# A change to a kernel

A Trainium2 kernel in raw Bass. Each change is traced through the code before it is run; then its result is given, and at the end why.

## The inputs

From the reference program:

~~~python
kernel_name = 'mk_gps_d1_gnn_r8_2ac593'
~~~

The reference program's inputs, by name, type and shape:

~~~text
x: float32 [1250, 512]
src: int32 [21250]
dst: int32 [21250]
L0_gnn_W1: float32 [512, 512]
L0_gnn_b1: float32 [512]
L0_gnn_W2: float32 [512, 512]
L0_gnn_b2: float32 [512]
L0_mix_Wq: float32 [512, 512]
L0_mix_Wkv: float32 [1024, 512]
L0_ffn_ln_scale: float32 [512]
L0_ffn_ln_bias: float32 [512]
L0_ffn_shared_in_w: float32 [2048, 512]
L0_ffn_shared_out_w: float32 [512, 1024]
L0_ffn_shared_out_b: float32 [512]
L0_ffn_expert_in_w: float32 [2048, 512]
L0_ffn_expert_out_weight: float32 [8, 512, 1024]
L0_ffn_expert_out_bias: float32 [8, 512]
L0_ffn_group_gate_w: float32 [2, 512]
L0_ffn_expert_gate_w: float32 [8, 512]
L0_ffn_group_bias: float32 [2]
L0_ffn_expert_bias: float32 [8]
~~~

## The kernel

This version passes the check below. Parts that the changes do not touch are left out, as marked.

~~~python
from contextlib import ExitStack
import numpy as np
import concourse.bass as bass
from concourse import mybir
F32 = mybir.dt.float32
F16 = mybir.dt.float16
I32 = mybir.dt.int32
U32 = mybir.dt.uint32
ALU = mybir.AluOpType
ACT = mybir.ActivationFunctionType
AX = mybir.AxisListType
N_NODES, D, HEADS, HID = 1250, 512, 8, 1024
N_EDGES = 21250
P = 125
T = N_NODES // P
KB = D // 128
HB = HID // 128
EXPERTS, GROUPS, PER_GROUP = 8, 2, 4
GATES = GROUPS + EXPERTS
CHUNKS = N_EDGES // P
HALF = CHUNKS // 2
COLS = [(0, 417), (417, 417), (834, 416)]
WIDE = 3 * 417
UNIT = 2048
MAX_TILES = (2 * N_NODES + EXPERTS * 127) // 128
# ... lines 26 to 35 stand in the diff
S_G = 2.0 ** -4
S_H = 2.0 ** 4
LN_EPS = 1e-5
ATT_EPS = 1e-6
IN_RANGE = "the tables of the chunk search stay within the chunks"
CO_SHIFT = 4096
class Region:
    def __init__(self, nc, start, size):
        self.nc, self.at, self.end = nc, start, start + size
    def put(self, name, shape, dt):
        size = int(np.prod(shape[1:])) * (2 if dt == F16 else 4)
        t = self.nc.alloc_sbuf_tensor_at(name, list(shape), dt, offset=self.at, align_bytes=4)
        self.at += (size + 3) // 4 * 4
        assert self.at <= self.end, (name, self.at, self.end)
        return t
def gps_layer(nc, d, out, hid_dram):
    with ExitStack() as ctx:
        base = (nc.sbuf_base + 31) // 32 * 32
# ... lines 54 to 56 left out
        def slots(first, n=1):
            return region(base + first * slot_bytes, n * slot_bytes)
        top = base + 16 * slot_bytes
        r_x = region(top, T * D * 4)
        r_stage = region(r_x.end, 2 * UNIT * 4)
        r_f = region(r_stage.end, T * D * 4)
        r_g = region(r_f.end, 20000)
        small = region(r_g.end, nc.sbuf_usable_end - r_g.end)
        wslots = slots(0, 16).put("wslots", [128, 16, 2, UNIT], F16)
        x_sb = r_x.put("x_sb", [P, T, D], F32)
        stage = r_stage.put("stage", [128, 2, UNIT], F32)
        def again(r):
            return region(r.end - size_of[r], size_of[r])
        size_of = {r_f: T * D * 4, r_g: 20000}
        xn = r_f.put("xn", [P, 2, T, D], F16)
        xnT = r_g.put("xnT", [128, 2, KB, N_NODES], F16)
# ... lines 73 to 83 stand in the diff
        dsti = r.put("dsti", [P, CHUNKS], I32)
        srcf = r.put("srcf", [P, CHUNKS + 2], F32)
        dstf = r.put("dstf", [P, CHUNKS + 2], F32)
        dst2 = r.put("dst2", [HALF, 2, P], I32)
        diag = r.put("diag", [HALF, 4, HALF], F16)
        mnmx = r.put("mnmx", [HALF, 4], F32)
        rngf = r.put("rngf", [T, 4, CHUNKS], F32)
        cup = r.put("cup", [T, 2, CHUNKS], F32)
# ... lines 92 to 107 stand in the diff
        rbuf = region(*spare).put("rbuf", [128, 2, 417], F32)
        adjT = region(r_q.end - 424, 3 * slot_bytes + 424).put("adjT", [P, T, N_NODES], F16)
        fT = again(r_f).put("fT", [128, 2, KB, N_NODES], F16)
        r = again(r_g)
        z2 = r.put("z2", [P, 2, D], F32)
        ft = r.put("ft", [128, 2, KB, P], F32)
        hot_p = r.put("hot_p", [P, 2 * T, 128], F16)
        hot_j = r.put("hot_j", [P, 2 * T, 4, JW], F16)
        lg = r.put("lg", [P, T, GATES], F32)
        identf = r.put("identf", [128, 128], F32)
        r = region(*spare)
        cntT = r.put("cntT", [EXPERTS + 1, N_NODES], F16)
        mask16 = r.put("mask16", [P, T, EXPERTS], F16)
# ... lines 121 to 141 stand in the diff
        y = r.put("y", [128, 2, D], F32)
        pad0 = r.put("pad0", [128, D], F32)
        heT = again(r_g).put("heT", [128, 2, 2, HB, 128], F16)
        ident = small.put("ident", [128, 128], F16)
        tri = small.put("tri", [128, 128], F16)
        ones = small.put("ones", [128, 128], F16)
        onesf = small.put("onesf", [128, 2], F32)
        b1 = small.put("b1", [128, KB], F32)
        b1s = small.put("b1s", [128, KB], F32)
        lnp = small.put("lnp", [128, 2, KB], F32)
        lns = small.put("lns", [128, 2, KB], F32)
        gw = small.put("gw", [128, KB, GATES], F32)
        gb = small.put("gb", [P, GATES], F32)
# ... lines 155 to 158 left out
        ve = small.put("ve", [P, 2, 1], F32)
        sd = small.put("sd", [P, 2, 1], F32)
# ... lines 161 to 165 left out
        bias9 = small.put("bias9", [EXPERTS + 1, 2, D], F16)
# ... lines 167 to 172 left out
        ps = ctx.enter_context(nc.psum_tensor("ps", [128, 8, 512], F32))
        ps16 = ps[:, :, :].bitcast(F16)
        def sem(name):
            return ctx.enter_context(nc.semaphore(name))
        edge_in, x_in, small_in, stage_in = sem("edge_in"), sem("x_in"), sem("small_in"), sem("stage_in")
        b2_in, hid_out, acc_out, pad_out = sem("b2_in"), sem("hid_out"), sem("acc_out"), sem("pad_out")
        const_ok, const2_ok = sem("const_ok"), sem("const2_ok")
        w_hi, w_lo = sem("w_hi"), sem("w_lo")
# ... lines 181 to 187 left out
        ln_bn, ln_mv, ln_ve, ln_sd, ln_r, z_ok = (
            sem("ln_bn"), sem("ln_mv"), sem("ln_ve"), sem("ln_sd"), sem("ln_r"), sem("z_ok"))
# ... lines 190 to 198 left out
        f1_ps, g_act, g_lo = sem("f1_ps"), sem("g_act"), sem("g_lo")
        w2_ps, x1_done, zt_ps, ft_act, f_hi, f_lo, gate_ps, lg_done = (
            sem("w2_ps"), sem("x1_done"), sem("zt_ps"), sem("ft_act"), sem("f_hi"), sem("f_lo"),
            sem("gate_ps"), sem("lg_done"))
        ei_ps, ei_sil, ei_mul, ei_hi, ei_lo = (
            sem("ei_ps"), sem("ei_sil"), sem("ei_mul"), sem("ei_hi"), sem("ei_lo"))
# ... lines 205 to 218 left out
        def tiles(eng, step, peeled=1):
            for i in range(peeled):
                step(i)
            with eng.Fori(peeled, T // 2) as i:
                step(i)
        def later(i, b, n=1):
            return not isinstance(i, int) or 2 * i + b >= n
        @block.sync
        def _(sp):
# ... lines 228 to 231 left out
            sp.dma_start(x_sb[0:112, :, :], xv[0:112]).then_inc(x_in, 16)
            sp.dma_start(x_sb[112:P, :, :], xv[112:P]).then_inc(x_in, 16)
# ... lines 234 to 237 left out
            sp.dma_start(gw[:, :, :], d["gate_w"]).then_inc(small_in, 16)
            sp.dma_start(gb[:, :], d["gate_b"].broadcast_to((P, GATES))).then_inc(small_in, 16)
            sp.dma_start(bias_in[0:EXPERTS, :], d["expert_b"]).then_inc(small_in, 16)
            sp.dma_start(bias_in[EXPERTS:EXPERTS + 1, :], d["shared_b"]).then_inc(small_in, 16)
# ... lines 242 to 250 left out
        def _(pool):
# ... lines 252 to 254 left out
            pool.affine_select(out=ident[:, :], in_=ident[:, :], compare_op=ALU.not_equal, fill=1.0,
                               base=0, pattern=[[-1, 128]], channel_multiplier=1).then_inc(const_ok, 1)
            pool.affine_select(out=tri[:, :], in_=ones[:, :], compare_op=ALU.is_gt, fill=0.0,
                               base=0, pattern=[[1, 128]], channel_multiplier=-1).then_inc(const_ok, 1)
            exact = {"allow_small_or_imprecise_dtypes": True}
            pool.iota(cup[:, 0, :], [[1, CHUNKS]], base=1, channel_multiplier=0, **exact).then_inc(const_ok, 1)
            pool.iota(cup[:, 1, :], [[-1, CHUNKS]], base=CHUNKS, channel_multiplier=0, **exact).then_inc(const_ok, 1)
            pool.iota(even[:, :], [[2, HALF]], base=0, channel_multiplier=0, **exact).then_inc(const_ok, 1)
            pool.iota(tlo[:, :], [[P, 2]], base=0, channel_multiplier=P, **exact).then_inc(const_ok, 1)
            pool.iota(iota[:, :], [[1, WIDE + 1]], base=0, channel_multiplier=0, **exact).then_inc(const_ok, 1)
            pool.iota(node_id[:, :], [[P, T]], base=0, channel_multiplier=1, **exact).then_inc(const_ok, 1)
            pool.memset(onesf[:, :], 1.0).then_inc(const_ok, 1)
            pool.iota(pad_row[:, :], [[1, 1]], base=N_NODES, channel_multiplier=1, **exact).then_inc(const_ok, 1)
            pool.memset(srcf[:, CHUNKS:], -1.0).then_inc(const_ok, 1)
            pool.memset(dstf[:, CHUNKS:], -1.0).then_inc(const_ok, 1)
            def ln_low(i):
                for b in range(2):
# ... lines 272 to 274 left out
                    pool.tensor_tensor(xn[:, 1, t, :], z1[:, b, :], xn[:, 0, t, :], ALU.subtract)\
                        .then_inc(xn_lo, 1)
            tiles(pool, ln_low)
            pool.wait_ge(b2_in, 16)
            def add_att(i):
                for b in range(2):
                    t = 2 * i + b
                    pool.tensor_tensor(x_sb[:, t, :], x_sb[:, t, :], b2b[:, :], ALU.add).then_inc(att_added, 1)
                    pool.wait_ge(att_added, 2 * t + 1)
                    pool.wait_ge(o_done, t + 1)
                    pool.sem_inc(passed, 1)
# ... lines 286 to 294 stand in the diff
                        n = 2 * (2 * i + b) + j
                        pool.wait_ge(ei_hi, n + 1)
# ... lines 297 to 302 stand in the diff
                        n = 3 * m2 + c
                        pool.wait_ge(si_hi, 6 * u + n + 1)
                        pool.tensor_tensor(hsl[:, 2 * u + m2, at:at + w], h32_s[:, n % 2, 0:w],
                                           hsh[:, 2 * u + m2, at:at + w], ALU.subtract).then_inc(si_lo, 1)
            pool.wait_ge(slots_ok, 1)
            with pool.Fori(0, 4) as u:
# ... lines 309 to 311 left out
            pool.wait_ge(hid_out, 16 * T)
            pool.wait_ge(slots_ok, 1)
            def fetch(i, b):
                j = 2 * i + b
                pool.tensor_copy(gcur[:, b:b + 1], gidx[:, bass.ds(j, 1)]).then_inc(idx_ok, 1)
                pool.wait_ge(idx_ok, j + 1)
                pool.sem_inc(passed, 1)
                pool.indirect_dma_start(
                    out=got[:, b, :], out_offset=None, in_=hid_dram[:, :],
                    in_offset=bass.IndirectOffsetOnAxis(ap=gcur[:, b:b + 1], axis=0)).then_inc(got_ok[b], 16)
            def put(i, b):
                j = 2 * i + b
                pool.tensor_copy(scur[:, b:b + 1], sidx[:, bass.ds(j, 1)]).then_inc(idx2_ok, 1)
                pool.wait_ge(idx2_ok, j + 1)
                pool.wait_ge(y_ok, j + 1)
                if later(i, b):
                    pool.wait_ge(added, 16 * j)
                pool.sem_inc(passed, 1)
                pool.indirect_dma_start(
                    out=out[:, :], out_offset=bass.IndirectOffsetOnAxis(ap=scur[:, b:b + 1], axis=0),
                    in_=y[:, b, :], in_offset=None, compute_op=ALU.add).then_inc(added, 16)
# ... lines 333 to 350 left out
        def _(act):
            def split_hi(u, slot, half=None):
                half = u % 2 if half is None else half
                act.wait_ge(stage_in, 16 * (u + 1))
                act.activation(wslots[:, slot, 0, :], stage[:, half, :], ACT.Copy, scale=S_W).then_inc(w_hi, 1)
            act.wait_ge(edge_in, 48)
            act.activation(dstf[:, 0:CHUNKS], dsti[:, :], ACT.Copy).then_inc(edges_f, 1)
            act.activation(srcf[:, 0:CHUNKS], srci[:, :], ACT.Copy).then_inc(edges_f, 1)
            act.wait_ge(small_in, n_small)
            act.activation(bias9[:, 0, :], bias_in[:, :], ACT.Copy, scale=S_W).then_inc(bias_hi, 1)
            act.activation(b1s[:, :], b1[:, :], ACT.Copy, scale=S_G).then_inc(par_ok, 1)
            act.activation(lns[:, :, :], lnp[:, :, :], ACT.Copy, scale=S_F).then_inc(par_ok, 1)
            def turn_out(t):
# ... lines 364 to 366 left out
                act.activation(o, v, ACT.Copy).then_inc(adj_out, 1)
            act.wait_ge(tab_ok, 1)
            split_hi(U_WK, SLOT_WK)
            def count_rows(i):
                for b in range(2):
                    t = 2 * i + b
                    act.wait_ge(ln_ve, t + 1)
                    act.activation(sd[:, b, :], ve[:, b, :], ACT.Sqrt).then_inc(ln_sd, 1)
# ... lines 375 to 379 left out
                    act.activation(a_row[:, b, 0:WIDE].rearrange("p (c w) -> p c w", c=3),
                                   ps[0:P, 3 * b:3 * b + 3, 0:417], ACT.Copy).then_inc(a_copied, 1)
# ... lines 382 to 384 left out
                    act.activation(xn[:, 0, t, :], z1[:, b, :], ACT.Copy).then_inc(xn_hi, 1)
# ... lines 386 to 393 left out
            def xcol(t):
                act.wait_ge(xcol_ps, t + 1)
                act.activation(xnT[:, :, :, bass.ds(t * P, P)],
                               ps[:, 6:8, 0:4 * P].rearrange("p a (k n) -> p a k n", k=KB),
                               ACT.Copy).then_inc(xcol_out, 1)
            act.wait_ge(bias_lo, 1)
            xcol(0)
            def keys(i, last=False):
                for b in range(2):
# ... lines 403 to 409 left out
                    act.activation(ebuf[0:P, b, :], ps[0:P, 2 * b, :], ACT.Relu,
                                   scale=-1 / (S_X * S_W)).then_inc(k_neg, 1)
                    act.activation(kbuf[:, b, :], ps[0:P, 2 * b, :], ACT.Relu, scale=1 / (S_X * S_W))
                    act.wait_ge(k_neg, t + 1)
                    act.activation(ebuf[0:P, b, :], ebuf[0:P, b, :], ACT.Exp, scale=-1.0).then_inc(k_act, 1)
# ... lines 415 to 419 left out
            def queries(i):
                for m2 in range(2):
                    for c, (at, w) in enumerate(COLS):
# ... lines 423 to 427 left out
                        act.activation(ebuf[:, n % 2, 0:w], ps[:, bank, 0:w], ACT.Relu,
                                       scale=-1 / (S_X * S_W)).then_inc(q_neg, 1)
                        act.activation(qT[:, 2 * i + m2, at:at + w], ps[:, bank, 0:w], ACT.Relu,
                                       scale=1 / (S_X * S_W))
                        act.wait_ge(q_neg, 6 * i + n + 1)
                        act.activation(ebuf[:, n % 2, 0:w], ebuf[:, n % 2, 0:w], ACT.Exp,
                                       scale=-1.0).then_inc(q_act, 1)
# ... lines 435 to 437 left out
            act.dma_start(b2b[:, :], d["b2"].broadcast_to((P, D))).then_inc(b2_in, 16)
            def sums(i):
                for m2 in range(2):
                    act.wait_ge(n_ps, 2 * i + m2 + 1)
                    for c, (at, w) in enumerate(COLS):
                        bank = [4, 5, 6, 7, 0, 1][3 * m2 + c]
                        act.activation(h1T[:, 0, 2 * i + m2, at:at + w], ps[:, bank, 0:w], ACT.Copy,
                                       scale=S_G / S_X).then_inc(n_hi, 1)
# ... lines 446 to 449 left out
            for u in range(4):
                split_hi(U_SIN + u, SLOT_SIN + u)
            act.wait_ge(par_ok, 2)
            def hidden(i):
                for m2 in range(2):
                    m = 2 * i + m2
                    for c, (at, w) in enumerate(COLS):
                        n = 3 * m2 + c
                        act.wait_ge(f1_ps, 6 * i + n + 1)
                        if not isinstance(i, int) or i or n >= 2:
                            act.wait_ge(g_lo, 6 * i + n - 1)
                        act.activation(rbuf[:, n % 2, 0:w], ps[:, 2 + n, 0:w], ACT.Relu,
                                       scale=1 / S_W, bias=b1s[:, m:m + 1])
                        act.activation(r1T[:, 0, m, at:at + w], ps[:, 2 + n, 0:w], ACT.Relu,
                                       scale=1 / S_W, bias=b1s[:, m:m + 1]).then_inc(g_act, 1)
            hidden(0)
# ... lines 466 to 516 stand in the diff
            act.wait_ge(slots_ok, 1)
            act.wait_ge(eid_ok, 1)
            def sin(u, first):
                split_hi(U_EXP + 2 + u, 2 + u)
                for m2 in range(2):
                    for c, (at, w) in enumerate(COLS):
# ... lines 523 to 526 left out
                        act.activation(sil_s[:, n % 2, 0:w], ps[:, 2 * c, 0:w], ACT.Silu,
                                       scale=1 / (S_F * S_W)).then_inc(si_sil, 1)
                        act.wait_ge(si_mul, 6 * u + n + 1)
                        act.activation(hsh[:, 2 * u + m2, at:at + w], h32_s[:, n % 2, 0:w], ACT.Copy)\
                            .then_inc(si_hi, 1)
            sin(0, True)
            with act.Fori(1, 4) as u:
                sin(u, False)
            act.wait_ge(cnt_ps, 1)
            for g, n in ((0, 4), (1, 4), (2, 2)):
                act.activation(cntT[0:EXPERTS, g * 500:g * 500 + n * P], ps[0:EXPERTS, [6, 7, 0][g], 0:n * P],
                               ACT.Copy, scale=S_H).then_inc(cnt_ok, 1)
            act.wait_ge(pad_ok, 1)
            act.dma_start(out[N_NODES:N_NODES + 128, :], pad0[:, :]).then_inc(pad_out, 16)
            for u in range(4):
                split_hi(U_EXP + 6 + u, 6 + u)
            def sout(i):
                for b in range(2):
                    t = 2 * i + b
                    act.wait_ge(so_done, t + 1)
                    act.dma_start(out[bass.ds(t * P, P), :], acc[:, b, :]).then_inc(acc_out, 16)
            with act.Fori(0, T // 2) as i:
                sout(i)
            act.wait_ge(acc_out, 16 * T)
            def turned_hi(i, b):
                j = 2 * i + b
                act.wait_ge(tr_ps, j + 1)
                if later(i, b, 2):
                    act.wait_ge(ex_ps, j - 1)
                act.activation(heT[:, b, 0, :, :], ps16[:, 4 + 2 * b, :].rearrange("p (h n) -> p h n", h=HB),
                               ACT.Copy).then_inc(ht_hi, 1)
            def weighted(i, b):
                j = 2 * i + b
                act.wait_ge(ex_ps, j + 1)
                if later(i, b, 2):
                    act.wait_ge(added, 16 * (j - 1))
                act.activation(y[:, b, :], ps[:, b, :], ACT.Copy, scale=wsl[:, bass.ds(j, 1)]).then_inc(y_ok, 1)
            def routed(i, units):
                for b in range(2):
                    turned_hi(i, 1) if b == 0 else turned_hi(i + 1, 0)
                    if units:
                        split_hi(2 * i + (U_LATE + b), 2 * i + (SLOT_LATE + b), (U_LATE + b) % 2)
# ... lines 569 to 571 left out
            with act.Fori(1, LATE // 2) as i:
                routed(i, True)
            with act.Fori(LATE // 2, MAX_TILES // 2) as i:
# ... lines 575 to 577 left out
        def _(dve):
# ... lines 579 to 583 left out
            def split_lo(u, slot, half=None):
                half = u % 2 if half is None else half
                dve.wait_ge(w_hi, u + 1)
                dve.scalar_tensor_tensor(out=wslots[:, slot, 1, :], in0=stage[:, half, :], scalar=S_W,
                                         in1=wslots[:, slot, 0, :], op0=ALU.mult, op1=ALU.subtract)\
                   .then_inc(w_lo, 1)
            def stats(n, b, src, scale, add):
# ... lines 591 to 596 left out
                dve.tensor_scalar(ve[:, b, :], mv[:, b, 1:2], scale, add, ALU.mult, ALU.add).then_inc(ln_ve, 1)
            def normalise(n, b, src, dst, scale):
                dve.wait_ge(ln_sd, n + 1)
                dve.reciprocal(rst[:, b, 0:1], sd[:, b, :]).then_inc(ln_r, 1)
                dve.wait_ge(ln_r, 4 * n + 1)
                dve.tensor_scalar(rst[:, b, 1:2], ve[:, b, :], rst[:, b, 0:1], rst[:, b, 0:1],
                                  ALU.mult, ALU.mult).then_inc(ln_r, 1)
                dve.wait_ge(ln_r, 4 * n + 2)
                dve.tensor_scalar(rst[:, b, 2:3], rst[:, b, 1:2], -0.5, 1.5, ALU.mult, ALU.add).then_inc(ln_r, 1)
                dve.wait_ge(ln_r, 4 * n + 3)
                dve.tensor_scalar(rst[:, b, 3:4], rst[:, b, 2:3], rst[:, b, 0:1], scale,
                                  ALU.mult, ALU.mult).then_inc(ln_r, 1)
                dve.wait_ge(ln_r, 4 * n + 4)
                dve.tensor_scalar(dst, src, mv[:, b, 0:1], rst[:, b, 3:4],
                                  ALU.subtract, ALU.mult).then_inc(z_ok, 1)
# ... lines 612 to 676 left out
            dve.scalar_tensor_tensor(out=bias9[:, 1, :], in0=bias_in[:, :], scalar=S_W, in1=bias9[:, 0, :],
                                     op0=ALU.mult, op1=ALU.subtract).then_inc(bias_lo, 1)
# ... lines 679 to 700 left out
            for h, lo in ((0, 0), (1, 64)):
                rows = slice(lo, lo + 64)
                dve.tensor_scalar(kvd[rows, :, lo:lo + 64],
                                  ps[rows, 4, :].rearrange("p (a c) -> p a c", a=KB)[:, :, lo:lo + 64],
                                  float(N_NODES), None, ALU.mult)
                ins = dve.tensor_copy(kvd[rows, :, 128 + h:129 + h],
                                      ps[rows, 5, 0:8].rearrange("p (a c) -> p a c", a=KB)[:, :, 0:1])
            ins.then_inc(kvd_ok, 1)
            dve.wait_ge(q_done, 12)
            def attend(i):
                for b in range(2):
# ... lines 712 to 719 left out
                    if later(i, b, 2):
# ... lines 721 to 729 left out
            tiles(dve, attend)
            for m in range(KB):
                for c, (at, w) in enumerate(COLS):
                    bank = [4, 5, 6, 7, 0, 1][3 * (m % 2) + c]
                    dve.wait_ge(n_hi, 3 * m + c + 1)
                    dve.scalar_tensor_tensor(out=h1T[:, 1, m, at:at + w], in0=ps[:, bank, 0:w], scalar=S_G / S_X,
                                             in1=h1T[:, 0, m, at:at + w], op0=ALU.mult, op1=ALU.subtract)\
                       .then_inc(n_lo, 1)
            for u in range(4):
                split_lo(U_SIN + u, SLOT_SIN + u)
            for m in range(KB):
                for c, (at, w) in enumerate(COLS):
                    n = 3 * m + c
                    dve.wait_ge(g_act, n + 1)
                    dve.tensor_tensor(r1T[:, 1, m, at:at + w], rbuf[:, n % 2, 0:w], r1T[:, 0, m, at:at + w],
                                      ALU.subtract).then_inc(g_lo, 1)
            for u in range(2):
                split_lo(U_SOUT + u, SLOT_SOUT + u)
# ... lines 748 to 793 stand in the diff
                return rt[:, k, :, 0:n]
            def wide(ap, n):
                return ap.broadcast_to((P, T, n))
            pg = PER_GROUP
            in1st, in2nd, best = rt[:, 0, :, 0:1], rt[:, 0, :, 1:2], rt[:, 0, :, 2:3]
            second, total, inv = rt[:, 0, :, 3:4], rt[:, 0, :, 4:5], rt[:, 0, :, 5:6]
            c1, c2 = rt[:, 0, :, 6:7], rt[:, 0, :, 7:8]
            link(dve.tensor_tensor(in2nd, lg[:, :, 1:2], lg[:, :, 0:1], ALU.is_gt))
            link(dve.tensor_scalar(in1st, in2nd, -1.0, 1.0, ALU.mult, ALU.add))
            link(dve.tensor_tensor(plane(3, pg), lg[:, :, 2:2 + pg], wide(in1st, pg), ALU.mult))
            link(dve.tensor_tensor(plane(4, pg), lg[:, :, 2 + pg:2 + 2 * pg], wide(in2nd, pg), ALU.mult))
            link(dve.tensor_tensor(plane(3, pg), plane(3, pg), plane(4, pg), ALU.add))
            link(dve.tensor_reduce(best, plane(3, pg), AX.X, ALU.max))
            dve.tensor_tensor(plane(1, pg), plane(3, pg), wide(best, pg), ALU.subtract).then_inc(sel_ok, 1)
            link(dve.tensor_scalar(rt[:, 5, 0, 0:pg], iop[0:P, 0:pg], -1.0, float(pg), ALU.mult, ALU.add))
# ... lines 809 to 836 left out
            dve.memset(cntT[:, :], S_H)
            link(dve.tensor_scalar(thr[:, :], iop[0:P, 0:JW + 1], 128.0, None, ALU.mult))
            dve.nop().then_inc(const2_ok, 1)
            dve.wait_ge(rank_ps, 1)
            taken = rt[:, 7, :, :].rearrange("p t e -> p (t e)").rearrange("p (e k) -> p e k", e=EXPERTS)
            link(dve.tensor_tensor(
                taken, ps[0:P, 6, 128:136].rearrange("p (e k) -> p e k", k=1).broadcast_to((P, EXPERTS, T)),
                thr[:, 0:T].rearrange("p (e k) -> p e k", e=1).broadcast_to((P, EXPERTS, T)), ALU.is_gt))
# ... lines 845 to 853 left out
            link(dve.tensor_tensor(
                hits, rt[0:1, 8, 2:3, 1:EXPERTS].broadcast_to((1, JW, EXPERTS - 1)),
                iop[0:1, 0:JW].rearrange("p (j e) -> p j e", e=1).broadcast_to((1, JW, EXPERTS - 1)), ALU.is_le))
# ... lines 857 to 859 left out
            link(dve.tensor_tensor(plane(6), ps[0:P, 6, 0:T * EXPERTS].rearrange("p (t e) -> p t e", t=T),
                                   rt[:, 8, 4:5, :].broadcast_to((P, T, EXPERTS)), ALU.add))
# ... lines 862 to 871 left out
            dve.tensor_tensor(hot_p[:, :, :],
                              iop[0:P, :].rearrange("p (n j) -> p n j", n=1).broadcast_to((P, 2 * T, 128)),
                              p_f.rearrange("p (n j) -> p n j", j=1).broadcast_to((P, 2 * T, 128)), ALU.is_equal)
            link(dve.tensor_tensor(hot_j[:, :, 3, :], ge16[:, :, 0:JW], ge16[:, :, 1:], ALU.subtract))
# ... lines 876 to 878 left out
            link(dve.tensor_tensor(lo_f, tk[:, 4, :], c16[:, :], ALU.subtract))
            def spread(ap):
                return ap.rearrange("p (n j) -> p n j", j=1).broadcast_to((P, 2 * T, JW))
            for k in range(2):
                half = slice(k * T, (k + 1) * T)
                dve.tensor_tensor(hot_j[:, half, 0, :], hot_j[:, half, 3, :],
# ... lines 885 to 890 left out
            link(dve.tensor_scalar(wsl[:, :], wlo_s, 1 / (S_H * S_W), None, ALU.mult))
            link(dve.scalar_tensor_tensor(out=wsl[:, :], in0=whi_s, scalar=1 / (S_H * S_W), in1=wsl[:, :],
# ... lines 893 to 896 left out
            def sin(u, first):
                split_lo(U_EXP + 2 + u, 2 + u)
                for m2 in range(2):
                    for c, (at, w) in enumerate(COLS):
                        n = 3 * m2 + c
                        dve.wait_ge(si_sil, 6 * u + n + 1)
                        if not first or n >= 2:
                            dve.wait_ge(si_lo, 6 * u + n - 1)
                        dve.scalar_tensor_tensor(out=h32_s[:, n % 2, 0:w], in0=ps[:, 2 * c + 1, 0:w],
                                                 scalar=S_H / (S_F * S_W), in1=sil_s[:, n % 2, 0:w],
                                                 op0=ALU.mult, op1=ALU.mult).then_inc(si_mul, 1)
            sin(0, True)
            with dve.Fori(1, 4) as u:
                sin(u, False)
            for u in range(4):
                split_lo(U_EXP + 6 + u, 6 + u)
            dve.wait_ge(si_lo, 24)
            def sout(i):
                for b in range(2):
                    t = 2 * i + b
                    dve.wait_ge(so_ps, t + 1)
                    if later(i, b):
                        dve.wait_ge(acc_out, 16 * t)
                    dve.scalar_tensor_tensor(out=acc[:, b, :], in0=ps[0:P, 6 + b, :], scalar=1 / (S_H * S_W),
                                             in1=x_sb[:, t, :], op0=ALU.mult, op1=ALU.add).then_inc(so_done, 1)
            tiles(dve, sout)
            def turned_lo(i, b):
                j = 2 * i + b
                dve.wait_ge(tr_ps, j + 1)
                if later(i, b, 2):
                    dve.wait_ge(ex_ps, j - 1)
                dve.tensor_copy(heT[:, b, 1, :, :], ps16[:, 5 + 2 * b, :].rearrange("p (h n) -> p h n", h=HB))\
                   .then_inc(ht_lo, 1)
            def routed(i, units):
                for b in range(2):
                    turned_lo(i, 1) if b == 0 else turned_lo(i + 1, 0)
                    if units:
                        split_lo(2 * i + (U_LATE + b), 2 * i + (SLOT_LATE + b), (U_LATE + b) % 2)
            turned_lo(0, 0)
            routed(0, True)
            with dve.Fori(1, LATE // 2) as i:
                routed(i, True)
            with dve.Fori(LATE // 2, MAX_TILES // 2) as i:
                routed(i, False)
        @block.tensor
        def _(pe):
            def product(out_ap, left, right, blocks, start=True, stop=True):
                for k in range(blocks):
                    for lh, rh in ((0, 0), (0, 1), (1, 0)):
                        ins = pe.matmul(out_ap, left(lh, k), right(rh, k), start=start and k + lh + rh == 0,
                                        stop=stop and k == blocks - 1 and lh == 1)
                return ins
            def weight(slot, h, k, at=0, n=512):
                return wslots[:, slot, h, k * 512 + at:k * 512 + at + n] if isinstance(at, int) else \
                    wslots[:, slot, h, bass.ds(at + k * 512, n)]
# ... lines 952 to 959 left out
            def turn(t, b, reused):
                pe.wait_ge(a_copied, t + 1)
                if reused:
# ... lines 963 to 1013 left out
            def keys(i, last=False):
                for b in range(2):
# ... lines 1016 to 1019 left out
                    for bank, s, done, free in ((2 * b, SLOT_WK, k_ps, k_act), (2 * b + 1, SLOT_WV, v_ps, v_done)):
                        if later(i, b, 2):
                            pe.wait_ge(free, t - 1)
                        product(ps[0:P, bank, :], lambda h, k: xnT[:, h, k, bass.ds(t * P, P)],
                                lambda h, k: weight(s, h, k), KB).then_inc(done, 1)
# ... lines 1025 to 1038 left out
            for m in range(KB):
                for c, (at, w) in enumerate(COLS):
# ... lines 1041 to 1043 left out
                    product(ps[:, [0, 1, 2, 3, 6, 7][n % 6], 0:w],
                            lambda h, k: weight(SLOT_WQ, h, k, m * 128, 128),
                            lambda h, k: xnT[:, h, k, at:at + w], KB).then_inc(q_ps, 1)
            pe.wait_ge(q_done, 12)
            pe.wait_ge(kvd_ok, 1)
            for t in range(T):
                if t >= 2:
                    pe.wait_ge(o_done, t - 1)
                for a in range(KB):
# ... lines 1053 to 1056 left out
            for m in range(KB):
# ... lines 1058 to 1070 left out
            for m in range(KB):
                for c, (at, w) in enumerate(COLS):
                    n = 3 * m + c
                    if n >= 6:
                        pe.wait_ge(g_act, n - 5)
                    product(ps[:, 2 + n % 6, 0:w], lambda h, k: weight(SLOT_W1, h, k, m * 128, 128),
# ... lines 1077 to 1127 stand in the diff
            pe.matmul(ps[0:P, 6, 0:T * EXPERTS], tri[0:P, 0:P], mask16[:, :, :], start=False, stop=True)
            pe.matmul(ps[0:P, 6, 128:128 + EXPERTS], ones[0:P, 0:P], before[:, T, :], start=True, stop=True)\
              .then_inc(rank_ps, 1)
            pe.wait_ge(hots_ok, 1)
            for n in range(2 * T):
                ins = pe.matmul(ps[:, 7, 0:4 * JW], hot_p[:, n, :], hot_j[:, n, :, :], start=n == 0,
# ... lines 1134 to 1136 left out
            def sin(u, first):
                for m2 in range(2):
                    for c, (at, w) in enumerate(COLS):
# ... lines 1140 to 1142 left out
                        for half in range(2):
                            ins = product(
                                ps[:, 2 * c + half, 0:w],
                                lambda h, k: wslots[:, SLOT_SIN + u, h,
                                                    ((m2 * 2 + half) * KB + k) * 128:((m2 * 2 + half) * KB + k + 1) * 128],
                                lambda h, k: fT[:, h, k, at:at + w], KB)
# ... lines 1149 to 1154 left out
            for t in range(T):
                ins = pe.matmul(ps[0:EXPERTS, [6, 7, 0][t // 4], (t % 4) * P:(t % 4 + 1) * P], mask16[:, t, :],
# ... lines 1157 to 1161 left out
            def sout(i):
                for b in range(2):
                    t = 2 * i + b
                    if later(i, b, 2):
                        pe.wait_ge(so_done, t - 1)
                    out_ap = ps[0:P, 6 + b, :]
                    for h in range(2):
                        pe.matmul(out_ap, cntT[:, bass.ds(t * P, P)], bias9[:, h, :], start=h == 0, stop=False)
                    product(out_ap, lambda h, k: (hsl if h else hsh)[:, k, bass.ds(t * P, P)],
                            lambda h, k: weight(SLOT_SOUT + k // 4, h, k % 4), HB, start=False).then_inc(so_ps, 1)
            tiles(pe, sout)
            def turn_rows(i, b):
                j = 2 * i + b
                pe.wait_ge(got_ok[b], 16 * i + 16)
                if later(i, b, 2):
# ... lines 1177 to 1183 left out
            def expert(i, b):
# ... lines 1185 to 1190 left out
                pe.wait_ge(w_lo, e * 2 + U_EXP + 2)
                product(ps[:, b, :], lambda h, k: heT[:, b, h, k, :],
                        lambda h, k: weight(e * 2 + k // 4, h, k % 4), HB).then_inc(ex_ps, 1)
# ... lines 1194 to 1249 left out
~~~

## The check

Each version is built for the chip and then run in the instruction-level simulator with its race detector on. The run must end, and the outputs must be finite and agree with the reference within bounds. A version can fail by a data race, a semaphore race, a deadlock, NaN or inf, wrong values, a read of memory that it has not written, or a refusal by the build. The simulator fills memory that was never written with NaN and refuses most reads of bytes that still belong to an earlier tile. The race detector takes semaphore waits and drains, with what follows from them, as order. Queue order serves between TensorE's matmuls and transposes, except in the row-tile case below; on another engine it does not order a compute instruction's write after an earlier compute instruction's read, whatever the distance. It also counts as data races, when nothing orders them, two engines on one PSUM bank and 32-partition quadrant, reads included; two matmuls from different row tiles of one tiling mode into one bank and quadrant; and two Pool instructions in which different Q7 cores both read or both write the same 16 partitions, the cores being counted from each operand's start partition. A wait on an engine's compute instruction covers its earlier compute instructions. Most reads of SBUF or PSUM bytes last written under another tensor's name are refused, padding included.

## Change 1, to the kernel above

~~~diff
--- before.py
+++ after.py
@@ -26,10 +26,10 @@
 JW = 32
 U_WK, U_WV, U_WQ, U_W1, U_W2, U_EIN, U_SIN, U_SOUT, U_EXP = 0, 1, 2, 3, 4, 5, 9, 13, 15
 N_UNITS = U_EXP + 2 * EXPERTS
-LATE = 6
+LATE = 8
 U_LATE = N_UNITS - LATE
-SLOT_WK, SLOT_WV, SLOT_WQ, SLOT_W1, SLOT_W2 = 6, 7, 8, 0, 1
-SLOT_EIN, SLOT_SIN, SLOT_SOUT, SLOT_LATE = 2, 6, 13, 16 - LATE
+SLOT_WK, SLOT_WV, SLOT_WQ, SLOT_W1, SLOT_W2 = 4, 5, 6, 14, 15
+SLOT_EIN, SLOT_SIN, SLOT_SOUT, SLOT_LATE = 0, 4, 11, 16 - LATE
 S_X = 2.0 ** 8
 S_F = 2.0 ** 6
 S_W = 2.0 ** 8
@@ -73,11 +73,11 @@
         h1T = again(r_g).put("h1T", [128, 2, KB, N_NODES], F16)
         r = again(r_g)
         bias_in = r.put("bias_in", [EXPERTS + 1, D], F32)
-        r = slots(2, 2)
+        r = slots(0, 2)
         hot_src = r.put("hot_src", [P, 4, WIDE + 1], F16)
         hot_dst = r.put("hot_dst", [P, 4, P + 1], F16)
         a_row = r.put("a_row", [P, 2, WIDE + 1], F16)
-        r = slots(4, 2)
+        r = slots(2, 2)
         hot_self = r.put("hot_self", [P, WIDE + 1], F16)
         z1 = r.put("z1", [P, 2, D], F32)
         srci = r.put("srci", [P, CHUNKS], I32)
@@ -92,16 +92,16 @@
         rsm = r.put("rsm", [T, 8], F32)
         rs16 = r.put("rs16", [T, 2], F16)
         even = r.put("even", [T, HALF], F32)
-        r = slots(9)
+        r = slots(7)
         kbuf = r.put("kbuf", [P, 2, D], F32)
         vbuf = r.put("vbuf", [P, 2, D], F32)
-        r = slots(9)
+        r = slots(7)
         kvd = r.put("kvd", [128, KB, 130], F32)
         b2b = r.put("b2b", [P, D], F32)
-        r_q = slots(10, 3)
+        r_q = slots(8, 3)
         qT = r_q.put("qT", [128, KB, N_NODES], F32)
         spare = (r_q.at, r_q.end - 424 - r_q.at)
-        r1T = slots(10, 3).put("r1T", [128, 2, KB, N_NODES], F16)
+        r1T = slots(8, 3).put("r1T", [128, 2, KB, N_NODES], F16)
         iota = region(*spare).put("iota", [P, WIDE + 1], F16)
         ebuf = region(*spare).put("ebuf", [128, 2, D], F32)
         att = region(*spare).put("att", [P, 2, D], F32)
@@ -121,21 +121,22 @@
         before = r.put("before", [P, T + 1, EXPERTS], F16)
         oh8 = r.put("oh8", [P, 2, T, EXPERTS], F32)
         tk = r.put("tk", [P, 8, 2 * T], F32)
-        r = slots(10, 2)
+        r = slots(14)
         sil = r.put("sil", [P, 2, D], F32)
         h32 = r.put("h32", [P, 2, D], F32)
+        r = slots(8, 2)
         rt = r.put("rt", [P, 12, T, EXPERTS], F32)
         iop = r.put("iop", [128, 128], F32)
         thr = r.put("thr", [P, JW + 1], F32)
         ge16 = r.put("ge16", [P, 2 * T, JW + 1], F16)
         c16 = r.put("c16", [P, 2 * T], F16)
         padw = r.put("padw", [128, JW], F32)
-        he = slots(15).put("he", [P, 2, 2, HID], F16)
-        r = slots(15)
+        he = slots(13).put("he", [P, 2, 2, HID], F16)
+        r = slots(13)
         sil_s = r.put("sil_s", [128, 2, 417], F32)
         h32_s = r.put("h32_s", [128, 2, 417], F32)
-        acc = slots(15).put("acc", [P, 2, D], F32)
-        hsh = slots(10, 3).put("hsh", [128, HB, N_NODES], F16)
+        acc = slots(13).put("acc", [P, 2, D], F32)
+        hsh = slots(8, 3).put("hsh", [128, HB, N_NODES], F16)
         hsl = again(r_g).put("hsl", [128, HB, N_NODES], F16)
         r = again(r_f)
         got = r.put("got", [128, 2, 2 * HID], F16)
@@ -286,9 +287,6 @@
                     pool.tensor_tensor(x_sb[:, t, :], x_sb[:, t, :], att[:, b, :], ALU.add)\
                         .then_inc(att_added, 1)
             tiles(pool, add_att)
-            pool.wait_ge(g_lo, 12)
-            pool.wait_ge(w2_ps, T)
-            pool.iota(iop[:, :], [[1, 128]], base=0, channel_multiplier=0, **exact).then_inc(const2_ok, 1)
             def ein_low(i):
                 for b in range(2):
                     for j in range(2):
@@ -297,6 +295,8 @@
                         pool.tensor_tensor(he[:, b, 1, j * 512:(j + 1) * 512], h32[:, j, :],
                                            he[:, b, 0, j * 512:(j + 1) * 512], ALU.subtract).then_inc(ei_lo, 1)
             tiles(pool, ein_low)
+            pool.wait_ge(w2_ps, T)
+            pool.iota(iop[:, :], [[1, 128]], base=0, channel_multiplier=0, **exact).then_inc(const2_ok, 1)
             def sin_low(u):
                 for m2 in range(2):
                     for c, (at, w) in enumerate(COLS):
@@ -466,51 +466,56 @@
             hidden(1)
             for u in range(2):
                 split_hi(U_SOUT + u, SLOT_SOUT + u)
-            def norm2(i):
-                for b in range(2):
-                    t = 2 * i + b
-                    act.wait_ge(ln_ve, T + t + 1)
-                    act.activation(sd[:, b, :], ve[:, b, :], ACT.Sqrt).then_inc(ln_sd, 1)
-                    if later(i, b):
-                        columns2(t - 1, 1 - b, later(i, b, 3))
             def columns2(t, b, reused):
                 act.wait_ge(zt_ps, t + 1)
                 if reused:
                     act.wait_ge(gate_ps, t - 1)
                     act.wait_ge(f_lo, t - 1)
                 for k in range(KB):
-                    ins = act.activation(ft[:, b, k, :], ps[:, 2 + b, k * P:(k + 1) * P], ACT.Identity,
+                    ins = act.activation(ft[:, b, k, :], ps[:, 6, k * P:(k + 1) * P], ACT.Identity,
                                          scale=lns[:, 0, k:k + 1], bias=lns[:, 1, k:k + 1])
                 ins.then_inc(ft_act, 1)
                 act.wait_ge(ft_act, t + 1)
                 act.activation(fT[:, 0, :, bass.ds(t * P, P)], ft[:, b, :, :], ACT.Copy).then_inc(f_hi, 1)
-            tiles(act, norm2)
-            columns2(T - 1, 1, True)
-            act.wait_ge(w2_ps, T)
+            def store_hidden(t, b):
+                act.wait_ge(ei_lo, 2 * t + 2)
+                act.dma_start(hid_dram[bass.ds(t * P, P), :].rearrange("p (h c) -> p h c", h=2),
+                              he[:, b, :, :]).then_inc(hid_out, 16)
+            def ein_silu(t, b, j, reused):
+                act.wait_ge(ei_ps, 2 * t + j + 1)
+                if reused:
+                    act.wait_ge(ei_mul, 2 * t + j - 1)
+                act.activation(sil[:, j, :], ps[0:P, 2 * j, :], ACT.Silu,
+                               scale=1 / (S_F * S_W)).then_inc(ei_sil, 1)
+            def ein_high(t, b, j):
+                act.wait_ge(ei_mul, 2 * t + j + 1)
+                act.activation(he[:, b, 0, j * 512:(j + 1) * 512], h32[:, j, :], ACT.Copy).then_inc(ei_hi, 1)
+            def norm2(i):
+                for b in range(2):
+                    t = 2 * i + b
+                    act.wait_ge(ln_ve, T + t + 1)
+                    act.activation(sd[:, b, :], ve[:, b, :], ACT.Sqrt).then_inc(ln_sd, 1)
+                    if later(i, b):
+                        ein_silu(t - 1, 1 - b, 0, later(i, b, 2))
+                        if later(i, b, 3):
+                            act.wait_ge(hid_out, 16 * (t - 2))
+                        if later(i, b, 2):
+                            store_hidden(t - 2, b)
+                        ein_high(t - 1, 1 - b, 0)
+                        ein_silu(t - 1, 1 - b, 1, later(i, b, 2))
+                    columns2(t, b, later(i, b, 2))
+                    if later(i, b):
+                        ein_high(t - 1, 1 - b, 1)
+            tiles(act, norm2, peeled=2)
+            ein_silu(T - 1, 1, 0, True)
+            act.wait_ge(hid_out, 16 * (T - 2))
+            store_hidden(T - 2, 0)
+            ein_high(T - 1, 1, 0)
+            ein_silu(T - 1, 1, 1, True)
+            ein_high(T - 1, 1, 1)
             for u in range(2):
                 split_hi(U_EXP + u, u)
-            def ein(i):
-                for b in range(2):
-                    t = 2 * i + b
-                    for j in range(2):
-                        n = 2 * t + j
-                        act.wait_ge(ei_ps, n + 1)
-                        if later(i, b):
-                            act.wait_ge(ei_mul, n - 1)
-                        act.activation(sil[:, j, :], ps[0:P, 4 * b + 2 * j, :], ACT.Silu,
-                                       scale=1 / (S_F * S_W)).then_inc(ei_sil, 1)
-                        if j == 0 and later(i, b, 2):
-                            act.wait_ge(hid_out, 16 * (t - 1))
-                        if j == 0 and later(i, b):
-                            act.wait_ge(ei_lo, 2 * t)
-                            act.dma_start(hid_dram[bass.ds((t - 1) * P, P), :].rearrange("p (h c) -> p h c", h=2),
-                                          he[:, 1 - b, :, :]).then_inc(hid_out, 16)
-                        act.wait_ge(ei_mul, n + 1)
-                        act.activation(he[:, b, 0, j * 512:(j + 1) * 512], h32[:, j, :], ACT.Copy).then_inc(ei_hi, 1)
-            tiles(act, ein)
-            act.wait_ge(ei_lo, 2 * T)
-            act.dma_start(hid_dram[(T - 1) * P:T * P, :].rearrange("p (h c) -> p h c", h=2),
-                          he[:, 1, :, :]).then_inc(hid_out, 16)
+            store_hidden(T - 1, 1)
             act.wait_ge(sel_ok, 1)
             act.activation(rt[:, 2, :, 0:PER_GROUP], rt[:, 1, :, 0:PER_GROUP], ACT.Exp).then_inc(sel_exp, 1)
             act.wait_ge(hid_out, 16 * T)
@@ -748,46 +753,42 @@
             dve.wait_ge(att_added, 2 * T)
             dve.wait_ge(f1_ps, 12)
             dve.tensor_copy(identf[:, :], ident[:, :]).then_inc(identf_ok, 1)
-            def columns2(t, b):
-                dve.wait_ge(f_hi, t + 1)
-                dve.tensor_tensor(fT[:, 1, :, bass.ds(t * P, P)], ft[:, b, :, :], fT[:, 0, :, bass.ds(t * P, P)],
-                                  ALU.subtract).then_inc(f_lo, 1)
+            def ein_product(t, b, j, reused):
+                dve.wait_ge(ei_sil, 2 * t + j + 1)
+                if reused:
+                    dve.wait_ge(ei_lo, 2 * t + j - 1)
+                dve.scalar_tensor_tensor(out=h32[:, j, :], in0=ps[0:P, 2 * j + 1, :],
+                                         scalar=S_H / (S_F * S_W), in1=sil[:, j, :],
+                                         op0=ALU.mult, op1=ALU.mult).then_inc(ei_mul, 1)
+            def logits(t):
                 dve.wait_ge(gate_ps, t + 1)
-                dve.scalar_tensor_tensor(out=lg[:, t, :], in0=ps[0:P, 4 + b, 0:GATES], scalar=1 / S_F,
+                dve.scalar_tensor_tensor(out=lg[:, t, :], in0=ps[0:P, 7, 0:GATES], scalar=1 / S_F,
                                          in1=gb[:, :], op0=ALU.mult, op1=ALU.add).then_inc(lg_done, 1)
-            def normalise2(t, b, reused):
-                if reused:
-                    dve.wait_ge(zt_ps, t - 1)
-                normalise(T + t, b, x_sb[:, t, :], z2[:, b, :], 1.0)
             def norm2(i):
                 for b in range(2):
                     t = 2 * i + b
                     dve.wait_ge(w2_ps, t + 1)
-                    dve.scalar_tensor_tensor(out=x_sb[:, t, :], in0=ps[0:P, b, :], scalar=1 / (S_G * S_W),
+                    dve.scalar_tensor_tensor(out=x_sb[:, t, :], in0=ps[0:P, 4 + b, :], scalar=1 / (S_G * S_W),
                                              in1=x_sb[:, t, :], op0=ALU.mult, op1=ALU.add).then_inc(x1_done, 1)
                     dve.wait_ge(x1_done, t + 1)
                     stats(T + t, b, x_sb[:, t, :], 1.0 + LN_EPS, LN_EPS * LN_EPS)
                     if later(i, b):
-                        normalise2(t - 1, 1 - b, later(i, b, 3))
+                        logits(t - 1)
                     if later(i, b, 2):
-                        columns2(t - 2, b)
-            tiles(dve, norm2)
-            normalise2(T - 1, 1, True)
-            columns2(T - 2, 0)
-            columns2(T - 1, 1)
+                        dve.wait_ge(zt_ps, t - 1)
+                    normalise(T + t, b, x_sb[:, t, :], z2[:, b, :], 1.0)
+                    if later(i, b):
+                        for j in range(2):
+                            ein_product(t - 1, 1 - b, j, later(i, b, 2))
+                    dve.wait_ge(f_hi, t + 1)
+                    dve.tensor_tensor(fT[:, 1, :, bass.ds(t * P, P)], ft[:, b, :, :],
+                                      fT[:, 0, :, bass.ds(t * P, P)], ALU.subtract).then_inc(f_lo, 1)
+            tiles(dve, norm2, peeled=2)
+            logits(T - 1)
+            for j in range(2):
+                ein_product(T - 1, 1, j, True)
             for u in range(2):
                 split_lo(U_EXP + u, u)
-            def ein(i):
-                for b in range(2):
-                    for j in range(2):
-                        n = 2 * (2 * i + b) + j
-                        dve.wait_ge(ei_sil, n + 1)
-                        if later(i, b):
-                            dve.wait_ge(ei_lo, n - 1)
-                        dve.scalar_tensor_tensor(out=h32[:, j, :], in0=ps[0:P, 4 * b + 2 * j + 1, :],
-                                                 scalar=S_H / (S_F * S_W), in1=sil[:, j, :],
-                                                 op0=ALU.mult, op1=ALU.mult).then_inc(ei_mul, 1)
-            tiles(dve, ein)
             dve.wait_ge(const2_ok, 1)
             dve.wait_ge(lg_done, T)
             def plane(k, n=EXPERTS):
@@ -1077,51 +1078,47 @@
                             lambda h, k: h1T[:, h, k, at:at + w], KB).then_inc(f1_ps, 1)
             pe.wait_ge(g_lo, 12)
             pe.wait_ge(identf_ok, 1)
+            pe.wait_ge(g_act, 12)
             def turn2(t, b, reused):
                 pe.wait_ge(z_ok, T + t + 1)
                 if reused:
-                    pe.wait_ge(ft_act, t - 1)
+                    pe.wait_ge(ft_act, t)
                 for k in range(KB):
-                    ins = pe.transpose(ps[:, 2 + b, k * P:(k + 1) * P], z2[:, b, k * 128:(k + 1) * 128],
+                    ins = pe.transpose(ps[:, 6, k * P:(k + 1) * P], z2[:, b, k * 128:(k + 1) * 128],
                                        identf[0:P, 0:P])
                 ins.then_inc(zt_ps, 1)
             def gates(t, b, reused):
                 pe.wait_ge(ft_act, t + 1)
                 if reused:
-                    pe.wait_ge(lg_done, t - 1)
+                    pe.wait_ge(lg_done, t)
                 for k in range(KB):
-                    ins = pe.matmul(ps[0:P, 4 + b, 0:GATES], ft[:, b, k, :], gw[:, k, :], start=k == 0,
+                    ins = pe.matmul(ps[0:P, 7, 0:GATES], ft[:, b, k, :], gw[:, k, :], start=k == 0,
                                     stop=k == KB - 1)
                 ins.then_inc(gate_ps, 1)
+            def ein(t, reused):
+                pe.wait_ge(f_lo, t + 1)
+                for j in range(2):
+                    if reused:
+                        pe.wait_ge(ei_mul, 2 * t + j - 1)
+                    for half in range(2):
+                        ins = product(ps[0:P, 2 * j + half, :],
+                                      lambda h, k: fT[:, h, k, bass.ds(t * P, P)],
+                                      lambda h, k: weight(SLOT_EIN + 2 * half + j, h, k), KB)
+                    ins.then_inc(ei_ps, 1)
             def norm2(i):
                 for b in range(2):
                     t = 2 * i + b
                     if later(i, b, 2):
                         pe.wait_ge(x1_done, t - 1)
-                    product(ps[0:P, b, :], lambda h, k: r1T[:, h, k, bass.ds(t * P, P)],
+                    product(ps[0:P, 4 + b, :], lambda h, k: r1T[:, h, k, bass.ds(t * P, P)],
                             lambda h, k: weight(SLOT_W2, h, k), KB).then_inc(w2_ps, 1)
                     if later(i, b):
-                        turn2(t - 1, 1 - b, later(i, b, 3))
-                    if later(i, b, 2):
-                        gates(t - 2, b, later(i, b, 4))
+                        gates(t - 1, 1 - b, later(i, b, 2))
+                        ein(t - 1, later(i, b, 2))
+                    turn2(t, b, later(i, b))
             tiles(pe, norm2, peeled=2)
-            turn2(T - 1, 1, True)
-            gates(T - 2, 0, True)
             gates(T - 1, 1, True)
-            pe.wait_ge(lg_done, T)
-            pe.wait_ge(f_lo, T)
-            def ein(i):
-                for b in range(2):
-                    t = 2 * i + b
-                    for j in range(2):
-                        if later(i, b, 2):
-                            pe.wait_ge(ei_mul, 2 * t + j - 3)
-                        for half in range(2):
-                            ins = product(ps[0:P, 4 * b + 2 * j + half, :],
-                                          lambda h, k: fT[:, h, k, bass.ds(t * P, P)],
-                                          lambda h, k: weight(SLOT_EIN + 2 * half + j, h, k), KB)
-                        ins.then_inc(ei_ps, 1)
-            tiles(pe, ein)
+            ein(T - 1, True)
             pe.wait_ge(ei_mul, 2 * T)
             pe.wait_ge(rank_in, 1)
             pe.matmul(ps[0:P, 6, 0:T * EXPERTS], ones[0:P, 0:P], before[:, 0:T, :], start=True, stop=False)
~~~

### Trace

1. Hunks in order.
 - Constants: `LATE` 6→8, so `U_LATE` = 31−8 = 23 and `SLOT_LATE` = 8. WK/WV/WQ move to slots 4/5/6, W1/W2 to 14/15, EIN to 0..3, SIN to 4..7, SOUT to 11..12.
 - Buffers: hot_src/hot_dst/a_row at slots 0-1, hot_self, z1 and edge data at 2-3, kbuf/kvd/b2b at 7, qT/r1T/hsh at 8-10, rt/iop group at 8-9, sil/h32 at 14, he/sil_s/acc at 13.
 - Pool: the `iop` iota moves after `ein_low` and loses its `g_lo` wait.
 - ACT: the expert-in SiLU, high split and hidden store are folded into `norm2`.
 - DVE: the same folding. w2 is now in banks 4+b, gates in 7, expert-in in 0..3.
 - PE: transposes in bank 6, gates in 7, `ein(t-1)` inside `norm2`, and a new `pe.wait_ge(g_act, 12)`.

2. Slot sizes. wslots is [128,16,2,2048] fp16, so 8192 bytes per slot per partition, with the high part in the first 4096 bytes. adjT starts 424 bytes before the end of slot 10 and is 25000 = 24576+424 bytes, ending with slot 13. W1 and W2 in 14 and 15 stay clear of it. sil and h32 take 4096+4096 = 8192 bytes, exactly slot 14.

3. Does sil in slot 14 overwrite W1 while PE still reads it? The first sil write follows `act.wait_ge(ei_ps, 2 * t + j + 1)`. PE issues expert-in after all f1 products, and matmuls complete in program order, so W1 is finished with.

4. Does the moved iota hit r1T, which shares slots 8-10? Its last reader is the w2 product of t=9, and `pool.wait_ge(w2_ps, T)` follows that. PE itself passed `g_lo` 12 first, so the removed wait is implied.

5. PSUM. Banks 2..7 held f1, and ACT's reads end at g_act = 12, which PE now awaits. Bank 6 is rewritten by turn2(t) after ft_act ≥ t, bank 7 by gates(t-1) after lg_done ≥ t-1. Bank pairs 2j, 2j+1 are rewritten for t-1 after `ei_mul, 2 * t + j - 1` (with its own t), which covers DVE's product and, through ei_sil, ACT's read.

6. Do the interleaved loops stall?
 - t=0: PE w2(0), DVE x1/stats, ACT sqrt, DVE normalise, PE turn2(0), ACT columns2(0), DVE f_lo=1.
 - t=1: PE w2(1), gates(0) with ft_act=1, ein(0) with f_lo=1. DVE logits(0), normalise(1), then ein_product(0,0) needs ei_sil=1, which ACT gives right after its square root. ACT ein_high(0,0) needs ei_mul=1, then gives ei_sil=2. DVE finishes and awaits f_hi=2. ACT columns2(1) needs zt_ps=2, which turn2(1) provides.
 - t=5: DVE ein_product(4,1) needs ei_lo=8, Pool's output for tile 3, whose ei_hi=8 came at the end of ACT trip 4.
 - t=9 and the tail follow the same pattern. No cycle appears.

7. he reuse. At t=5 ACT waits hid_out ≥ 48 (tiles 0,1,2 stored), stores tile 3, then overwrites tile 2's buffer with tile 4. The store of tile 3 has `ei_lo, 2 * t + 2` = 8. This is covered, and so is the tail with 16*(T-2).

8. SIN now occupies 4..7 while `split_hi(U_EXP + 2 + u, 2 + u)` writes slots 2..5 inside the sin loop. Is slot 4 overwritten at u=2 while PE reads it? SIN unit 0 is read in sin(0) only. Before u=2, ACT has passed si_mul = 12, whose DVE products consumed sin(1)'s banks, so PE is past sin(0). Slot 5 at u=3 closes likewise.

9. The early expert units after the loop are untouched by the diff: `for u in range(4): split_hi(U_EXP + 6 + u, 6 + u)` on ACT and `split_lo(U_EXP + 6 + u, 6 + u)` on DVE. They write units 21,22,23,24 into slots 6,7,8,9. Formerly hsh stood in 10-12 and LATE=6 left exactly slots 0..9 as early. Now `hsh = slots(8,3)` starts in slot 8. Are slots 8 and 9 free here? hsh was filled in sin and is read by PE's `(hsl if h else hsh)[:, k, bass.ds(t * P, P)]` in sout, which comes after. They are not free.

10. Bytes: hsh is 8×2500 = 20000 bytes. Slot 8 covers blocks k=0..2 and part of 3; slot 9 covers the rest of 3 up to part of 6. Unit 23's high part overwrites k=0 and most of k=1.

11. Does anything order those writes after the PE reads? ACT's split of unit 23 waits only for stage_in ≥ 16*24, after the cnt_ps and pad_ok waits; the printed staging dependencies concern w_hi/w_lo, not so_ps. In PE's sout, t=0 and t=1 have no wait of their own, and the lead-in (1157-1161) is left out. A wait there that put reads after the split would only make PE read weights. ACT waits for so_done only later, in its own sout, so no printed line puts PE's t=0,1 reads before the split.

12. From t=2, PE waits so_done ≥ 1, and DVE gives that only after its four split_lo calls. So reads for t ≥ 2 come after the overwrite on every schedule and find bytes written under wslots. Those are refused too, if reached.

13. Order of the two. The splits of 21 and 22 each take roughly 2 µs by the Trainium skill's ScalarE figures (one element per cycle over 2048), and unit 23 must also be staged by a 1 MiB DMA. PE's first two sout tiles are about 26 matmuls of 512 columns each, so they plausibly overlap the writes. The unordered pair is a race whichever lands first.

14. Further along, `routed` starts at U_LATE = 23 and splits units 23 and 24 again. Their stage_in counts are already met, while the stage halves may be receiving units 25 and 26. That is a second fault, met later.

15. Weighing: the merged norm2 loop closes. The fault is the unchanged four-unit early split against hsh moved to slot 8. The forecast is an unordered ACT write of slot 8 (or its DVE low half) against PE's hsh reads in the first sout tiles, reported as a data race. The refused foreign-name read is the nearest alternative.

Verdict before the run: it fails with a data race (chance of passing: 4 in 100).

### Result

The version failed with a data race.

~~~text
RaceCondition: Single-core race (core 0)
WRITE(wslots_49) without proper synchronization with prior op READ(hsh_108) which is PE instruction #2946, but this WRITE is only synchronized with PE instructions through #2942.
Prior Instruction I-5706 :  PE Matmult out=[dt.float32@ps_set+3072:[[4096, 125], [1, 512]]] in=[dt.float16@wslots_49_set+47104:[[65536, 128], [1, 512]], dt.float16@hsh_108_set:[[10000, 128], [1, 125]]] start_tensor_calc=False stop_tensor_calc=False tile_size=(128, 128) tile_position=(0, 0) 
Current Instruction I-1348 : ACT Activation wait:S[stage_in]>=384 out=[dt.float16@wslots_49_set+32768:[[65536, 128], [1, 2048]]] in=[dt.float32@stage_51_set+2048:[[4096, 128], [1, 2048]], 0, 256, 0] func=ActivationFunctionType.Copy  update:S[w_hi]++1
~~~

## Trying a fix

Step 9 found this fault. `stage_in>=384` is 16*24, unit 23's split; offset 32768 is slot 8. ACT is ordered only through PE #2942, while #2946 reads `hsh_108`. The early loops must stop at `SLOT_LATE`, on ACT and DVE alike; `routed` already supplies units 23 and 24.

~~~diff
--- before.py
+++ after.py
@@ -544,5 +544,5 @@
             act.wait_ge(pad_ok, 1)
             act.dma_start(out[N_NODES:N_NODES + 128, :], pad0[:, :]).then_inc(pad_out, 16)
-            for u in range(4):
+            for u in range(SLOT_LATE - 6):
                 split_hi(U_EXP + 6 + u, 6 + u)
             def sout(i):
@@ -910,5 +910,5 @@
             with dve.Fori(1, 4) as u:
                 sin(u, False)
-            for u in range(4):
+            for u in range(SLOT_LATE - 6):
                 split_lo(U_EXP + 6 + u, 6 + u)
             dve.wait_ge(si_lo, 24)
~~~

Both loops now split units 21 and 22 into slots 6 and 7, whose shared-expert readers are finished. Unit 23 enters slot 8 only after `acc_out` reaches 16*T, so every `hsh` read is over, and each of the 31 units is split once. The new risk is a stall if an early tile needs a late expert, or a left-out line still counting four units. Neither looks likely. Chance of passing: 87 in 100.

The patched version passed the check.

The pass confirms that the conflict is gone and the staging still closes; the patched version was not run on a chip. The patch cures the fault: each late unit waits for `routed`. Units 23 and 24 no longer overlap the shared expert's output product. That all 31 units are split once, and that ACT's `routed` starts at unit 23, rests partly on left-out lines. Neither hunk was tested alone.

## Why change 1 failed

The deciding rule is the check's: a write on one engine needs waits or drains that order it after an earlier read of the same bytes on another engine. Before the change the early units needed no such order against the `hsh` reads, since they ended in slot 9 and `hsh` began in slot 10.

A chip would be harmed too. The Trainium skill's architecture page calls unsynchronized access to the same memory a real hazard. In addition, DVE gives `so_done` only after its four splits, so every tile from t=2 reads overwritten `hsh`.

The trace in hindsight. Step 9 decided it, and steps 10 and 11 carried it to the right pair.

Step 13's "first two sout tiles are about 26 matmuls of 512 columns each" holds only when read per tile: each tile has 2 bias matmuls plus 8 × 3, so two tiles have 52.

Step 11 left PE's lead-in (1157-1161) open; the message settles that doubt.

Step 14's repeated units 23 and 24 show in DVE's `routed(0, True)`, since `U_LATE` is 23. The patched version lacks the repeat, as its early loops end at unit 22. What the stage halves would have held by then rests on left-out staging lines, and the failing run stopped before it.

To carry over. When a change alters a count such as `LATE` and moves buffers over reused slots, recompute the range of every loop that still has its trip count as a literal. Compare each slot it writes with the buffers now living there and with the wait that ends their reads.
